# A change to a kernel

A Trainium2 kernel in raw Bass. Each change is traced through the code before it is run; then its result is given, and at the end why.

## The inputs

From the reference program:

~~~python
kernel_name = 'mk_xattn_ffn_d1_seqx_r4_41db5a'
~~~

The reference program's inputs, by name, type and shape:

~~~text
x: float32 [8, 256, 256]
ctx_1024: float32 [8, 120, 256]
mask_SxS2_bk1: bool [256, 120]
mask_BxS2_bf0: bool [8, 120]
L0_xattn_Wq: float32 [256, 256]
L0_xattn_bq: float32 [256]
L0_xattn_Wk: float32 [256, 256]
L0_xattn_bk: float32 [256]
L0_xattn_Wv: float32 [256, 256]
L0_xattn_bv: float32 [256]
L0_xattn_Wo: float32 [256, 256]
L0_xattn_bo: float32 [256]
L0_ffn_router_w: float32 [256, 8]
L0_ffn_router_b: float32 [8]
L0_ffn_expert_w: float32 [8, 256, 256]
L0_ffn_expert_b: float32 [8, 256]
~~~

## The kernel

This version passes the check below. Parts that the changes do not touch are left out, as marked.

~~~python
from contextlib import ExitStack
import concourse.bass as bass
from concourse import mybir
F32 = mybir.dt.float32
F32R = mybir.dt.float32r
BF16 = mybir.dt.bfloat16
U8 = mybir.dt.uint8
U32 = mybir.dt.uint32
I32 = mybir.dt.int32
ALU = mybir.AluOpType
ACT = mybir.ActivationFunctionType
AX_X = mybir.AxisListType.X
P = 128
BIG = float(2 ** 100)
EPS = 1e-5
def xattn_moe_kernel(nc, x, ctx_in, masks_in, pads_in, Wq, Wk, Wv, Wo, bq_bk, bv, bo,
                     router_w, router_b, expert_w, expert_b, out):
    B, T, D = x.shape
    S = 120
    Q = 30
    E = router_w.shape[1]
    H = 16
    DK = D // H
    SCALE = 1.0 / float(DK) ** 0.5
    KC = D // P
    TH = T // P
    G = 4
    NQ = H // G
    NP = TH * 2
    NF = 8
    NT = B * TH
    NJ = S // Q
    FB = (0, 5, B)
    NSP = [(FB[p + 1] - FB[p]) * TH for p in range(2)]
    NBP = [n + E - 1 for n in NSP]
    NB = sum(NBP)
    HR = 20
    CW = D + 4
    C_GATE, C_ID, C_MEAN, C_DEV = D, D + 1, D + 2, D + 3
    NS = max(NSP)
    CAPR = P + NS * P
    U0 = CAPR // P
    es = ExitStack()
    bias_d = nc.dram_tensor("expert_bias_parts", [2, E, D], F32).ap()
    rows_d = [nc.dram_tensor(f"rows_by_expert_{p}", [E * CAPR, CW], F32).ap() for p in range(2)]
    out_rows = out.rearrange("b t d -> (b t) d")
    with es:
        def sb(name, shape, dt=F32):
            return es.enter_context(nc.sbuf_tensor(name, shape, dt))
        def sem(name):
            return es.enter_context(nc.semaphore(name))
# ... lines 52 to 141 left out
        ps = [es.enter_context(nc.psum_tensor(f"ps{i}", [P, 512], F32)) for i in range(4)]
        two = [es.enter_context(nc.psum_tensor(f"two{i}", [P, 2, 512], F32)) for i in range(2)]
        TR, PJ, OV = ps[0], ps[1], ps[3]
        SC = [two[r // 2][:, r % 2, :] for r in range(4)]
        RT = ps[2]
# ... lines 147 to 150 left out
        def tile_row(r):
            return slice(32 * r, 32 * r + 32)
        def keys_of(ap):
            return ap.rearrange("p (j q) -> p j q", j=NJ)[:, :, 0:Q]
        NCONST = 19
        NLATE = 12
        S_ = {}
        def s(name):
            if name not in S_:
                S_[name] = sem(name)
            return S_[name]
        for n in ("d_w0 d_w1 d_w2 d_w3 d_e d_bqk d_mk d_kp d_bv d_bias d_z0 d_z1 d_c0 d_c1 d_sc0 d_sc1 d_ebs d_ebp "
                  "c_pool c_nm c_late c_ebp c_warm c_dve c_va v_bv a_T a_mk a_kbH a_kbL "
                  "g_r1 g_r2 p_xT p_q p_k p_v p_st p_pv p_mx p_T p_ot p_on p_op p_hT p_lg "
                  "v_kp a_xT a_qH a_kH a_exp a_oT a_hT a_hn a_le "
                  "v_ve1 v_xn v_qL v_kL v_va v_mx v_on v_x1 v_ve2 v_nb v_lc v_oh "
                  "a_ov v_bo p_rk v_slot v_be a_eb v_eb p_bT a_bT a_ob p_by v_by "
                  "dve").split() + [f"d_x{b}" for b in range(B)] + [f"d_hb{i}" for i in range(HR)] + [f"d_o{i}" for i in range(HR)]:
            s(n)
        block = es.enter_context(nc.Block())
        ITER = range(-1, B)
        def phase(b):
            return int(b >= FB[1])
        def phase_of_block(j):
            return int(j >= NBP[0])
        def place_in_cum(t):
            return t + phase(t // TH)
        def hidden_bank(b):
            return PJk if B - 3 <= b < B - 1 else TRk
        TURN = [SC[0][:, 0:D], SC[1][:, 0:D]]
        PROD = [SC[2][:, 0:D], SC[3][:, 0:D], OV[:, 0:D]]
        def tiles(b):
            return slice(TH * b, TH * b + TH)
        @block.sync
        def _(sp):
            def load(b):
                sp.dma_start(xr[:, tiles(b), 0:D], x[b].rearrange("(h p) d -> p h d", p=P)).then_inc(s(f"d_x{b}"), 16)
            load(0)
            sp.dma_start(ctxs[:, 0, :, :], ctx_in[:, 0, :, :]).then_inc(s("d_c0"), 16)
            sp.dma_start(bqk[:, :, :], bq_bk).then_inc(s("d_bqk"), 16)
            sp.dma_start(am8[:, :], masks_in).then_inc(s("d_mk"), 16)
            load(1)
            sp.wait_ge(s("c_pool"), 1)
            for r in range(NP):
                sp.dma_start(kp8[32 * r + Q:32 * r + Q + 1, :, :], pads_in).then_inc(s("d_kp"), 16)
            sp.dma_start(bv_b[:, :], bv.partition_broadcast(P)).then_inc(s("d_bv"), 16)
            sp.dma_start(rb_b[:, :], router_b.partition_broadcast(P)).then_inc(s("d_bias"), 16)
            sp.dma_start(eb[:, :], expert_b).then_inc(s("d_bias"), 16)
            sp.dma_start(r_nat[:, :, :], router_w.rearrange("(k p) e -> p k e", p=P)).then_inc(s("d_bias"), 16)
            sp.dma_start(bo_b[:, :], bo.partition_broadcast(P)).then_inc(s("d_bias"), 16)
            sp.wait_ge(s("d_w2"), 16)
            for b in range(2, B):
                load(b)
            for k in range(KC):
                sp.dma_start(ew[:, k, :, :], expert_w.rearrange("e (k p) d -> k p e d", p=P)[k]).then_inc(s("d_e"), 16)
            sp.wait_ge(s("c_dve"), 2)
            zeros = zer[:, :].unsqueeze(1).to_broadcast([P, E, CW])
            sp.dma_start(rows_d[0].rearrange("(e r) d -> r e d", e=E)[0:P], zeros).then_inc(s("d_z0"), 16)
            sp.wait_ge(s("a_eb"), 1)
            sp.wait_ge(s("v_eb"), 1)
            sp.dma_start(bias_d.rearrange("n e d -> e n d"), ebs[:, :, :].bitcast(F32)).then_inc(s("d_ebs"), 16)
            sp.wait_ge(s("d_ebs"), 16)
            sp.wait_ge(s("c_ebp"), 2 + E // 2)
            for n in range(2):
                sp.dma_start(ebp[n:n + 1, :, :].bitcast(F32), bias_d[n:n + 1]).then_inc(s("d_ebp"), 16)
            sp.dma_start(rows_d[1].rearrange("(e r) d -> r e d", e=E)[0:P], zeros).then_inc(s("d_z1"), 16)
            rows = {}
            def load_addresses(p, n):
                some = range(n, min(n + 4, NBP[p]))
                _, values = nc.values_load_multi_w_load_instructions(
                    ra[0:1, p, some.start:some.stop], (mybir.EngineType.SP,), min_val=0, max_val=E * CAPR - P,
                    skip_runtime_bounds_check_because="a block starts at most CAPR - P rows into its expert's range")
                rows.update(zip(some, values))
            def load_block(j):
                p = phase_of_block(j)
                n = j - NBP[0] * p
                if n % 4 == 0 and n:
                    load_addresses(p, n)
                if j >= HR:
                    sp.wait_ge(s(f"d_o{j % HR}"), 16 * (j // HR))
                sp.dma_start(hb[:, j % HR, :], rows_d[p][bass.ds(rows[n], P), :]).then_inc(s(f"d_hb{j % HR}"), 16)
            for p in range(2):
                sp.wait_ge(s("v_be"), 2 * p + 1)
                load_addresses(p, 0)
                sp.wait_ge(s(f"d_z{p}"), 16)
                sp.wait_ge(s(f"d_sc{p}"), 16 * NSP[p])
                for j in range(NBP[p]):
                    load_block(NBP[0] * p + j)
            for i in range(HR):
                sp.wait_ge(s(f"d_o{i}"), 16 * len([j for j in range(NB) if j % HR == i]))
        @block.gpsimd
        def _(pool):
# ... lines 243 to 267 left out
            for e in range(2):
                pool.tensor_copy(keys_of(msel[:, e, :]),
                                 idq[:, e:e + 1].unsqueeze(2).to_broadcast([P, NJ, Q])).then_inc(c, 1)
            def late_constants():
                n = s("c_late")
                pool.iota(iota8[:, :], pattern=[[1, E]], base=0, channel_multiplier=0,
                          allow_small_or_imprecise_dtypes=True).then_inc(n, 1)
                pool.memset(utri[:, :], 1.0).then_inc(n, 1)
                pool.memset(tri8[:, :, :], 1.0).then_inc(n, 1)
                pool.memset(onesb[:, :], 1.0).then_inc(n, 1)
                pool.iota(j128[:, :, :], pattern=[[CAPR, E], [P, NS]], base=P, channel_multiplier=0,
                          allow_small_or_imprecise_dtypes=True).then_inc(n, 1)
                pool.iota(jrow[:, :], pattern=[[P, NBP[0]]], base=0, channel_multiplier=0,
                          allow_small_or_imprecise_dtypes=True).then_inc(n, 1)
                pool.iota(jblk[:, :], pattern=[[1, NBP[0]]], base=0, channel_multiplier=0,
                          allow_small_or_imprecise_dtypes=True).then_inc(n, 1)
                for p in range(2):
                    pool.iota(cum[:, TH * FB[p] + p, :], pattern=[[U0, E]], base=1, channel_multiplier=0,
                              allow_small_or_imprecise_dtypes=True).then_inc(n, 1)
                pool.iota(xr[:, :, C_ID].bitcast(I32), pattern=[[P, NT]], base=0, channel_multiplier=1).then_inc(n, 1)
                pool.wait_ge(n, NLATE - 2)
                pool.affine_select(out=utri[:, :], in_=utri[:, :], compare_op=ALU.is_gt, fill=0.0,
                                   base=0, pattern=[[1, P]], channel_multiplier=-1).then_inc(n, 1)
                pool.affine_select(out=tri8[:, :, :], in_=tri8[:, :, :], compare_op=ALU.is_ge, fill=0.0,
                                   base=0, pattern=[[1, E], [-1, E]], channel_multiplier=0).then_inc(n, 1)
            def bias_operands():
                n = s("c_ebp")
                pool.memset(oner[:, :].bitcast(F32), 0.0).then_inc(n, 1)
                for e in range(0, E, 2):
                    pool.memset(ebp[:, e:e + 2, :].bitcast(F32), 0.0).then_inc(n, 1)
                pool.wait_ge(n, 1)
                pool.memset(oner[0:2, :].bitcast(F32), 1.0).then_inc(n, 1)
            def rsqrt1(b):
                pool.wait_ge(s("v_ve1"), b + 1)
                if b >= 1:
                    pool.wait_ge(s("v_xn"), b)
                pool.tensor_tensor(rs1[:, :], ve1[:, :], mhalf[:, :], ALU.pow).then_inc(s("g_r1"), 1)
            def rsqrt2(b):
                pool.wait_ge(s("v_ve2"), b + 1)
                pool.tensor_tensor(rs2[:, tiles(b)], ve2[:, :], mhalf[:, :], ALU.pow).then_inc(s("g_r2"), 1)
            def scatter(b):
                p = phase(b)
                if b == FB[p]:
                    pool.wait_ge(s(f"d_z{p}"), 16)
                    pool.wait_ge(s("c_late"), NLATE)
                pool.wait_ge(s("v_slot"), b + 1)
                for t in range(TH * b, TH * b + TH):
                    pool.indirect_dma_start(rows_d[p], bass.IndirectOffsetOnAxis(ap=slot[:, t:t + 1], axis=0),
                                            xr[:, t, :], None).then_inc(s(f"d_sc{p}"), 16)
            def store_block(j):
                pool.wait_ge(s("v_by"), j + 1)
                pool.indirect_dma_start(out_rows, bass.IndirectOffsetOnAxis(
                    ap=hb[:, j % HR, C_ID:C_ID + 1].bitcast(U32), axis=0), ob[:, j % HR, :], None,
                    bounds_check=B * T - 1, oob_is_err=False).then_inc(s(f"d_o{j % HR}"), 16)
            rsqrt1(0)
            pool.memset(nm[:, :, :, :, :], 0.0).then_inc(s("c_nm"), 1)
            rsqrt1(1)
            for i in ITER:
                A, C = i + 2, i - 1
                if i == -1:
                    late_constants()
                if A + 1 < B:
                    rsqrt1(A + 1)
                if 0 <= i - 3:
                    if i < B - 1:
                        pool.wait_ge(s("p_st"), 2 * NP * (i + 1))
                    scatter(i - 3)
                if i == 1:
                    bias_operands()
                if 0 <= C < B:
                    rsqrt2(C)
            scatter(B - 3)
            store_block(0)
            rsqrt2(B - 1)
            for j in range(1, 4):
                store_block(j)
            scatter(B - 2)
            store_block(4)
            scatter(B - 1)
            for j in range(5, NB):
                store_block(j)
        RT_LG = RT[:, 256:256 + TH * E].rearrange("p (h e) -> p h e", h=TH)
        RT_RK = RT[:, 272:272 + TH * E].rearrange("p (h e) -> p h e", h=TH)
        RT_TOT = RT[:, 288:288 + E]
        RTb = RT[:, 0:KC * T // 2].bitcast(BF16).rearrange("p (c t) -> p c t", c=KC)
        @block.tensor
        def _(pe):
            def three(out_ap, l, r):
                n = 0
                for k in range(KC):
                    for a, c in ((l[0], r[0]), (l[0], r[1]), (l[1], r[0])):
                        n += 1
                        t = pe.matmul(out_ap, a(k), c(k), start=(n == 1), stop=(n == 3 * KC))
                return t
            def turn4(bank, src):
                for k in range(KC):
                    for h in range(TH):
                        t = pe.transpose(bank[:, k, h * P:(h + 1) * P], src(h, k), identf[:, :])
                return t
            def full(out_ap, l, r):
                for k in range(KC):
                    t = pe.matmul(out_ap, l(k), r(k), start=(k == 0), stop=(k == KC - 1))
                return t
            def a_keys(b):
                if b == 0:
                    pe.wait_ge(s("d_w1"), 16)
                pe.wait_ge(s("d_c1") if b else s("d_c0"), 16)
                for m in range(KC):
                    t = full(TR[:, m * S:(m + 1) * S], lambda k: w_nat[:, 1, k, m * P:(m + 1) * P],
                             lambda k: keys_of(ctxs[:, b, k, :]))
                t.then_inc(s("p_k"), 1)
            def a_values(b):
                if b == 0:
                    pe.wait_ge(s("d_w2"), 16)
                read("v_kL", b)
                full(TR[:, 0:D], lambda k: ctxs[:, b, k, :], lambda k: w_nat[:, 2, k, :]).then_inc(s("p_v"), 1)
            def a_x_turn(b):
                pe.wait_ge(s("v_xn"), b + 1)
                turn4(PJk, lambda h, k: xn[:, h, k * P:(k + 1) * P]).then_inc(s("p_xT"), 1)
            def a_queries(b):
                pe.wait_ge(s("a_xT"), b + 1)
                if b == 0:
                    pe.wait_ge(s("d_w0"), 16)
                for m in range(KC):
                    t = full(PJk[:, m, :], lambda k: w_nat[:, 0, k, m * P:(m + 1) * P], lambda k: xT[:, k, :])
                t.then_inc(s("p_q"), 1)
            def mx(b, h):
                if h == 0:
                    if b == 0:
                        pe.wait_ge(s("a_mk"), 3)
                    pe.wait_ge(s("v_kp"), 1 if b < 2 else 2)
                for g in range(NP // 2):
                    pair = (2 * g, 2 * g + 1)
                    if b >= 1:
                        pe.wait_ge(s("a_exp"), NP * (b - 1) + NP // 2 * h + g + 1)
                    elif h == 1:
                        pe.wait_ge(s("v_mx"), g + 1)
                    for j in range(NJ):
                        for r in pair:
                            pe.matmul(SC[r][:, 0:G * S].rearrange("p (g s) -> p g s", g=G)[:, :, j * Q:(j + 1) * Q],
                                      am[tile_row(r), j, h * P:(h + 1) * P],
                                      idb[tile_row(r), b, j * Q:(j + 1) * Q].unsqueeze(1).to_broadcast([32, G, Q]),
                                      start=(j == 0), stop=False)
                    if h == 0 and g == 0:
                        pe.wait_ge(s("a_kbH"), b + 1)
                        pe.wait_ge(s("a_qH"), KC * (b + 1))
                    for c in range(KC):
                        for r in pair:
                            t = pe.matmul(SC[r][:, c * 2 * S:(c + 1) * 2 * S], qH[tile_row(r), b % 3, c, h * P:(h + 1) * P],
# ... lines 417 to 458 left out
            def c_out_turn(b):
                pe.wait_ge(s("a_ov"), 2 * b + 2)
                for h, bank in ((1, PJ), (0, TR)):
                    if h == 0:
                        read("v_va", b + 3)
                    else:
                        read("v_x1", b - 1)
                        read("v_qL", b + 2)
                    for g in range(H // G):
                        t = pe.transpose(bank[:, g * P:(g + 1) * P], ou[:, g, h * P:(h + 1) * P], identf[:, :])
                    t.then_inc(s("p_ot"), 1)
            def c_norm_turn(b):
                pe.wait_ge(s("v_on"), TH * (b + 1))
                turn4(TRk, lambda h, k: on[:, h, k * P:(k + 1) * P]).then_inc(s("p_on"), 1)
            def c_project(b):
                pe.wait_ge(s("a_oT"), b + 1)
                if b == 0:
                    pe.wait_ge(s("d_w3"), 16)
                for h in range(TH):
                    for k in range(KC):
                        t = pe.matmul(PJk[:, h, :], oT[:, k, h * P:(h + 1) * P], w_nat[:, 3, k, :],
                                      start=(k == 0), stop=(k == KC - 1))
                t.then_inc(s("p_op"), 1)
            def c_hidden_turn(b):
                pe.wait_ge(s("a_hn"), b + 1)
                turn4(hidden_bank(b), lambda h, k: xr[:, TH * b + h, k * P:(k + 1) * P]).then_inc(s("p_hT"), 1)
            def c_logits(b):
                pe.wait_ge(s("a_hT"), b + 1)
                if b == 0:
                    pe.wait_ge(s("d_bias"), 16 * 4)
                if b >= 1:
                    pe.wait_ge(s("v_lc"), b)
                    pe.wait_ge(s("v_slot"), b)
                if b == FB[1]:
                    pe.wait_ge(s("v_be"), 2)
                for h in range(TH):
                    t = full(RT_LG[:, h, :], lambda k: hT[:, k, h * P:(h + 1) * P], lambda k: r_nat[:, k, :])
                t.then_inc(s("p_lg"), 1)
            def r_ranks(b):
                pe.wait_ge(s("v_oh"), b + 1)
                if b == 0:
                    pe.wait_ge(s("c_late"), NLATE)
                if b >= 1:
                    pe.wait_ge(s("v_slot"), b)
                for h in range(TH):
                    t = TH * b + h
                    pe.matmul(RT_RK[:, h, :], utri[:, :], oh[:, t, :], start=True, stop=False)
                    m = pe.matmul(RT_RK[:, h, :], onesb[:, :], cum[:, place_in_cum(t), :], start=False, stop=True)
                if b + 1 in FB:
                    m = pe.matmul(RT_TOT, onesb[:, :], cum[:, place_in_cum(t) + 1, :], start=True, stop=True)
                m.then_inc(s("p_rk"), 1)
            experts = {}
            def block_step(j):
                if j < NB:
                    p = phase_of_block(j)
                    n = j - NBP[0] * p
                    if n == 0:
                        pe.wait_ge(s("v_be"), 2 * p + 2)
                    if n % 4 == 0:
                        some = range(n, min(n + 4, NBP[p]))
                        _, values = nc.values_load_multi_w_load_instructions(
                            be[0:1, p, some.start:some.stop], (mybir.EngineType.PE,), min_val=0, max_val=E - 1,
                            skip_runtime_bounds_check_because="DVE takes the minimum with E - 1")
                        experts.update((NBP[0] * p + a, v) for a, v in zip(some, values))
                    pe.wait_ge(s(f"d_hb{j % HR}"), 16 * (j // HR + 1))
                    if j == 0:
                        pe.wait_ge(s("v_mx"), NP * B)
                        pe.wait_ge(s("a_exp"), NP * B)
                    if j >= 2:
                        pe.wait_ge(s("a_bT"), j - 1)
                    for k in range(KC):
                        t = pe.transpose(TURN[j % 2][:, k * P:(k + 1) * P],
                                         hb[:, j % HR, k * P:(k + 1) * P], identf[:, :])
                    t.then_inc(s("p_bT"), 1)
                if j >= 2:
                    m = j - 2
                    e = experts.pop(m)
                    pe.wait_ge(s("a_bT"), m + 1)
                    if m == 0:
                        pe.wait_ge(s("d_ebp"), 32)
                        pe.wait_ge(s("c_ebp"), 2 + E // 2)
                        pe.wait_ge(s("d_e"), 16 * KC)
                    if m >= 3:
                        pe.wait_ge(s("v_by"), m - 2)
                    prod = PROD[m % 3].rearrange("p (o d) -> p o d", o=1)
                    pe.matmul(prod, oner[:, :], ebp[:, bass.ds(e, 1), :], start=True, stop=False)
                    for k in range(KC):
                        t = pe.matmul(prod, bT[:, m % 3, k, :], ew[:, k, bass.ds(e, 1), :], start=False, stop=(k == KC - 1))
                    t.then_inc(s("p_by"), 1)
            def read(name, b, per=1):
                if 0 <= b < B:
                    pe.wait_ge(s(name), per * (b + 1))
# ... lines 551 to 553 left out
            pe.wait_ge(s("c_warm"), 1)
            keep_warm(9)
            a_keys(0)
            keep_warm(4)
            pe.wait_ge(s("c_pool"), NCONST)
            a_x_turn(0)
            keep_warm(3)
            a_queries(0)
            a_values(0)
            for i in ITER:
                A, M, C, R = i + 2, i + 1, i - 1, i - 2
                isA, isM, isS, isC, isR = (0 <= n < B for n in (A, M, i, C, R))
                for f in range(NF):
                    if f == 0:
                        if isS:
                            st(i, 0)
                        if i == -1:
                            mx(M, 0)
                            read("v_va", M)
                            a_keys(A)
                    if f == 1:
                        if isA and i >= 0:
                            a_values(A)
                        if isC:
                            c_out_turn(C)
                    if f == 2:
                        if isM and i >= 0:
                            mx(M, 0)
                    if f == 3:
                        if isS:
                            pv(i, 0)
                            pv(i, 1)
                        if isR:
                            pe.wait_ge(s("v_on"), TH * C + 2)
                            c_hidden_turn(R)
                        if i == B - 1:
                            c_norm_turn(C)
                        if isA:
                            if isC:
                                pe.wait_ge(s("v_on"), TH * C + 1)
                            read("v_qL", M)
                            a_x_turn(A)
                    if f == 4:
                        if isS:
                            st(i, 1)
                        if i == -1:
                            mx(M, 1)
                            a_values(A)
                    if f == 5:
                        if isC:
                            if isR:
                                pe.wait_ge(s("a_hT"), R + 1)
                            if i < B - 1:
                                c_norm_turn(C)
                            else:
                                c_project(C)
                        if isR and i < B - 1:
                            c_logits(R)
                        if isA:
                            a_queries(A)
                    if f == 6:
                        if isM and i >= 0:
                            mx(M, 1)
                    if f == 7:
                        if isS:
                            pv(i, 2)
                            pv(i, 3)
                        if isC and i < B - 1:
                            read("v_qL", A)
                            c_project(C)
                        if i == B - 1:
                            c_logits(R)
                        if i == 0:
                            read("v_va", A)
                            a_keys(A + 1)
                            keep_warm(4, RT)
                        if isM:
                            read("v_slot", R - 1)
                            turn_max(M)
                        if A + 1 < B and i:
                            read("v_va", A)
                            a_keys(A + 1)
                        if isR and i < B - 1:
                            if isM:
                                pe.wait_ge(s("a_T"), M + 1)
                            r_ranks(R)
            c_out_turn(B - 1)
            block_step(0)
            block_step(1)
            c_norm_turn(B - 1)
            c_hidden_turn(B - 2)
            r_ranks(B - 3)
            block_step(2)
            pe.wait_ge(s("a_hT"), B - 1)
            c_project(B - 1)
            block_step(3)
            c_logits(B - 2)
            block_step(4)
            block_step(5)
            r_ranks(B - 2)
            c_hidden_turn(B - 1)
            block_step(6)
            c_logits(B - 1)
            block_step(7)
            block_step(8)
            r_ranks(B - 1)
            for j in range(9, NB + 2):
                block_step(j)
        @block.scalar
        def _(act):
            def block_copy(m):
                act.wait_ge(s("p_bT"), m + 1)
                if m >= 3:
                    act.wait_ge(s("p_by"), m - 2)
                act.activation(bT[:, m % 3, :, :], TURN[m % 2], ACT.Copy).then_inc(s("a_bT"), 1)
            def block_residual(m):
                if m >= HR:
                    act.wait_ge(s(f"d_o{m % HR}"), 16 * (m // HR))
                row = hb[:, m % HR, :]
                act.activation(ob[:, m % HR, :], row[:, 0:D], ACT.Identity, scale=row[:, C_DEV:C_DEV + 1],
                               bias=row[:, C_MEAN:C_MEAN + 1]).then_inc(s("a_ob"), 1)
            def block_step(j):
                if j < NB:
                    block_copy(j)
                if j >= 1:
                    block_residual(j - 1)
            def exp(b, e):
                for g in range(NP // 2):
                    act.wait_ge(s("p_st"), 2 * NP * b + NP * e + 2 * g + 2)
                    if b or e:
                        act.wait_ge(s("p_pv"), NQ * b + 2 * e - 1 + g)
                    act.activation(pr[:, 2 * g:2 * g + 2, :, :], two[g][:, :, :], ACT.Exp, scale=SCALE,
                                   bias=kpf[:, b:b + 1]).then_inc(s("a_exp"), 1)
            def out_copy(b, half):
                act.wait_ge(s("p_pv"), 4 * b + 2 * half + 2)
                if b >= 1:
                    act.wait_ge(s("p_ot"), TH * b)
                act.activation(ou[:, 2 * half:2 * half + 2, :], OVg, ACT.Copy).then_inc(s("a_ov"), 1)
            def keys_high(b):
                act.wait_ge(s("p_k"), b + 1)
                if b >= 1:
                    act.wait_ge(s("v_kL"), b)
                    act.wait_ge(s("a_kbH"), b)
                for m in range(KC):
                    act.activation(kH[:, m, :], TR[:, m * S:(m + 1) * S], ACT.Identity,
                                   bias=bqk[:, 1, m:m + 1]).then_inc(s("a_kH"), 1)
            def x_high(b):
                act.wait_ge(s("p_xT"), b + 1)
                if b >= 1:
                    act.wait_ge(s("p_q"), b)
                act.activation(xT[:, :, :], PJ[:, :], ACT.Copy).then_inc(s("a_xT"), 1)
            def queries_high(b):
                act.wait_ge(s("p_q"), b + 1)
                for m in range(KC):
                    act.activation(qH[:, b % 3, m, :], PJk[:, m, :], ACT.Identity,
                                   bias=bqk[:, 0, m:m + 1]).then_inc(s("a_qH"), 1)
            def gate_exp(b):
                act.wait_ge(s("v_lc"), b + 1)
                act.activation(le[:, :, :], lc[:, :, :], ACT.Exp).then_inc(s("a_le"), 1)
            def norm_high(b):
                act.wait_ge(s("p_on"), b + 1)
                if b >= 1:
                    act.wait_ge(s("p_op"), b)
                act.activation(oT[:, :, :], TR[:, :], ACT.Copy).then_inc(s("a_oT"), 1)
            def hidden_high(b):
                act.wait_ge(s("p_hT"), b + 1)
                if b >= 1:
                    act.wait_ge(s("p_lg"), b)
                act.activation(hT[:, :, :], hidden_bank(b), ACT.Copy).then_inc(s("a_hT"), 1)
            def max_copy(b):
                act.wait_ge(s("p_T"), b + 1)
                act.activation(tX[:, b % 2, :, :], RTb, ACT.Copy).then_inc(s("a_T"), 1)
            def hidden(b):
                act.wait_ge(s("v_nb"), b + 1)
                for h in range(TH):
                    t = TH * b + h
                    a = act.activation(xr[:, t, 0:D], xr[:, t, 0:D], ACT.Identity, scale=rs2[:, t:t + 1],
                                       bias=nb2[:, t:t + 1])
                a.then_inc(s("a_hn"), 1)
# ... lines 733 to 745 left out
                    act.wait_ge(s("c_dve"), 4)
                for e in range(2):
                    a = act.activation(kbH[:, b % 3, :, e, :].rearrange("p k (j q) -> p k j q", j=NJ)[:, :, :, 0:Q],
                                       kH[:, :, :].rearrange("p k (j q) -> p k j q", j=NJ).bitcast(F32), ACT.Copy,
                                       scale=ind[:, e:e + 1])
                a.then_inc(s("a_kbH"), 1)
            def keys_masked_low(b):
                act.wait_ge(s("v_kL"), b + 1)
                for e in range(2):
                    a = act.activation(kbL[:, b % 3, :, e, :].rearrange("p k (j q) -> p k j q", j=NJ)[:, :, :, 0:Q],
                                       kL[:, b % 2, :, :].rearrange("p k (j q) -> p k j q", j=NJ), ACT.Copy,
                                       scale=ind[:, e:e + 1])
                a.then_inc(s("a_kbL"), 1)
            def split_expert_bias():
                act.wait_ge(s("d_bias"), 16 * 4)
                act.activation(ebs[:, 0, :], eb[:, :], ACT.Copy).then_inc(s("a_eb"), 1)
            act.dma_start(w_nat[:, 1, :, :], Wk).then_inc(s("d_w1"), 16)
            act.dma_start(w_nat[:, 0, :, :], Wq).then_inc(s("d_w0"), 16)
            act.wait_ge(s("c_warm"), 1)
            act.activation(lc[:, 0, 0:1], warm[:, 0:1], ACT.Exp)
            act.wait_ge(s("d_c0"), 16)
            act.dma_start(w_nat[:, 2, :, :], Wv).then_inc(s("d_w2"), 16)
            act.dma_start(ctxs[:, 1:B, :, :], ctx_in[:, 1:B, :, :]).then_inc(s("d_c1"), 16)
            act.dma_start(w_nat[:, 3, :, :], Wo).then_inc(s("d_w3"), 16)
            act.wait_ge(s("d_bqk"), 16)
            keys_high(0)
            x_high(0)
            masks()
            keys_masked_high(0)
            queries_high(0)
            keys_masked_low(0)
            for i in ITER:
                A, M, C, R = i + 2, i + 1, i - 1, i - 2
                isA, isM, isS, isC, isR = (0 <= n < B for n in (A, M, i, C, R))
                for f in range(NF):
                    if f == 0:
                        if i == -1:
                            keys_high(A)
                        if isS:
                            exp(i, 0)
                    if f == 1:
                        if isR:
                            hidden(R)
                    if f == 2:
                        if isA and i >= 0:
                            keys_masked_high(A)
                    if f == 3:
                        if isS:
                            out_copy(i, 0)
                        if isR:
                            hidden_high(R)
                        if i == B - 1:
                            norm_high(C)
                        if isA:
                            x_high(A)
                        if i == -1:
                            keys_masked_high(A)
                    if f == 4:
                        if isS:
                            exp(i, 1)
                    if f == 5:
                        if isR and i < B - 1:
                            gate_exp(R)
                        if isC and i < B - 1:
                            norm_high(C)
                        if isA:
                            queries_high(A)
                    if f == 7:
                        if isS:
                            out_copy(i, 1)
                        if i == B - 1:
                            gate_exp(R)
                        if i == -1:
                            max_copy(M)
                        if isA:
                            keys_masked_low(A)
                        if isM and i >= 0:
                            max_copy(M)
                        if A + 1 < B:
                            keys_high(A + 1)
                        if i == 0:
                            split_expert_bias()
            block_step(0)
            block_step(1)
            hidden(B - 2)
            norm_high(B - 1)
            hidden_high(B - 2)
            block_step(2)
            block_step(3)
            block_step(4)
            hidden(B - 1)
            gate_exp(B - 2)
            block_step(5)
            hidden_high(B - 1)
            block_step(6)
            block_step(7)
            gate_exp(B - 1)
            for j in range(8, NB + 1):
                block_step(j)
        @block.vector
        def _(v):
            cnt = [0]
            def link(ins):
                cnt[0] += 1
                ins.then_inc(s("dve"), 1)
                v.wait_ge(s("dve"), cnt[0])
            v.memset(warm[:, :], 1.0).then_inc(s("c_warm"), 1)
            v.memset(zer[:, :], 0.0).then_inc(s("c_dve"), 1)
            v.wait_ge(s("c_dve"), 1)
            v.memset(zer[:, C_ID:C_ID + 1].bitcast(U32), 2 * B * T).then_inc(s("c_dve"), 1)
            v.memset(done[:, :, 0:1], 1.0).then_inc(s("c_dve"), 1)
            def ln_stats(b, stt, mvt, vet, name):
                for h in range(TH):
                    i = v.bn_stats(stt[:, h, :], xr[:, TH * b + h, 0:D])
                link(i)
                for h in range(TH):
                    i = v.bn_aggr(mvt[:, h, :], stt[:, h, :])
                link(i)
                v.tensor_scalar(vet[:, :], mvt[:, :, 1], EPS, None, ALU.add).then_inc(s(name), 1)
            def ln1_stats(b):
                v.wait_ge(s(f"d_x{b}"), 16)
                if b >= 1:
                    v.wait_ge(s("g_r1"), b)
                    v.wait_ge(s("v_xn"), b)
                ln_stats(b, st1, mv1, ve1, "v_ve1")
            def ln1_apply(b):
                v.wait_ge(s("g_r1"), b + 1)
                if b >= 1:
                    v.wait_ge(s("p_xT"), b)
                for h in range(TH):
                    i = v.tensor_scalar(xn[:, h, :], xr[:, TH * b + h, 0:D], mv1[:, h, 0:1], rs1[:, h:h + 1],
                                        ALU.subtract, ALU.mult)
                i.then_inc(s("v_xn"), 1)
            def output_bias(b):
                if b == 0:
                    v.wait_ge(s("d_bias"), 16 * 4)
                v.wait_ge(s("v_xn"), b + 1)
                v.tensor_tensor(xr[:, tiles(b), 0:D], xr[:, tiles(b), 0:D],
                                bo_b[:, :].unsqueeze(1).to_broadcast([P, TH, D]), ALU.add).then_inc(s("v_bo"), 1)
            def keys_low(bn):
                v.wait_ge(s("a_kH"), KC * (bn + 1))
                if bn >= 2:
                    v.wait_ge(s("a_kbL"), bn - 1)
                for m in range(KC):
                    i = v.scalar_tensor_tensor(out=kL[:, bn % 2, m, :], in0=TR[:, m * S:(m + 1) * S],
                                               scalar=bqk[:, 1, m:m + 1], in1=kH[:, m, :].bitcast(F32),
                                               op0=ALU.add, op1=ALU.subtract)
                i.then_inc(s("v_kL"), 1)
            def padded_keys(lo, hi):
                v.tensor_tensor(idb[:, lo:hi, :].rearrange("p b (j q) -> p (b j) q", j=NJ),
                                kp8[:, lo:hi, :].rearrange("p b (j q) -> p (b j) q", j=NJ),
                                idq[:, 0:Q].unsqueeze(1).to_broadcast([P, (hi - lo) * NJ, Q]), ALU.add).then_inc(s("v_kp"), 1)
            def keys_of_a_batch():
                v.tensor_reduce(keys_in[:, :], idq[:, 0:Q], AX_X, ALU.add).then_inc(s("c_va"), 1)
                v.wait_ge(s("c_va"), 1)
                v.tensor_copy(va[:, :, :, 1, :].rearrange("p n h d -> p (n h) d"),
                              keys_in[:, 0:1].unsqueeze(2).to_broadcast([P, 3 * H, DK])).then_inc(s("c_va"), 1)
                v.wait_ge(s("d_bv"), 16)
                v.tensor_scalar(bv_b[:, :], bv_b[:, :], keys_in[:, 0:1], None, ALU.mult).then_inc(s("v_bv"), 1)
                v.wait_ge(s("v_bv"), 1)
            def values(bn):
                v.wait_ge(s("p_v"), bn + 1)
                if bn >= 3:
                    v.wait_ge(s("p_pv"), NQ * (bn - 2))
                v.tensor_tensor(va[:, bn % 3, :, 0, :], TR[:, 0:D].rearrange("p (h d) -> p h d", h=H),
                                bv_b[:, :].rearrange("p (h d) -> p h d", h=H), ALU.add).then_inc(s("v_va"), 1)
            def empty_rows(b):
                v.wait_ge(s("v_mx"), NP * (b + 1))
                link(v.tensor_scalar(mg[:, :], nm[:, b % 2, :, 0, 0], BIG / 2, None, ALU.is_lt))
                link(v.reciprocal(mr[:, :], mg[:, :]))
                link(v.tensor_tensor(nanf[:, b % 2, :], mg[:, :], mr[:, :], ALU.mult))
            def queries_low(bn):
# ... lines 918 to 924 left out
                i.then_inc(s("v_qL"), 1)
            def route_logits(b):
                v.wait_ge(s("p_lg"), b + 1)
                link(v.tensor_tensor(lg[:, :, :], RT_LG,
                                     rb_b[:, :].unsqueeze(1).to_broadcast([P, TH, E]), ALU.add))
                for h in range(TH):
                    i = v.max(mx8[:, h, :], lg[:, h, :])
                link(i)
                v.tensor_tensor(lc[:, :, :], lg[:, :, :], mx8[:, :, 0:1].to_broadcast([P, TH, E]),
                                ALU.subtract).then_inc(s("v_lc"), 1)
                for h in range(TH):
                    i = v.max_index(ix8[:, h, :], mx8[:, h, :], lg[:, h, :])
                link(i)
                link(v.tensor_scalar(ixf[:, :], ix8[:, :, 0], float(E - 1), None, ALU.min))
            def route_choice(b):
                for h in range(TH):
                    i = v.tensor_scalar(oh[:, TH * b + h, :], iota8[:, :], ixf[:, h:h + 1], None, ALU.is_equal)
                link(i)
                for h in range(TH):
                    t = TH * b + h
                    c = place_in_cum(t)
                    i = v.tensor_tensor(cum[:, c + 1, :], cum[:, c, :], oh[:, t, :], ALU.add)
                    if h == 0:
                        link(i)
                i.then_inc(s("v_oh"), 1)
                v.wait_ge(s("a_le"), b + 1)
                link(v.tensor_reduce(sm[:, :], le[:, :, :], AX_X, ALU.add))
                v.reciprocal(xr[:, tiles(b), C_GATE], sm[:, :])
            def slots(b):
                v.wait_ge(s("p_rk"), b + 1)
                link(v.tensor_tensor(rk[:, :, :], RT_RK, oh[:, tiles(b), :], ALU.mult))
                v.tensor_reduce(slot[:, tiles(b)], rk[:, :, :], AX_X, ALU.max).then_inc(s("v_slot"), 1)
            def block_counts(p):
                if p == 0:
                    v.wait_ge(s("a_T"), B)
                link(v.tensor_copy(tot[:, :], RT_TOT))
                link(v.tensor_tensor(cmpn[:, :, :], tot[:, :].unsqueeze(2).to_broadcast([P, E, NS]), j128[:, :, :], ALU.is_gt))
                link(v.tensor_reduce(nblk[:, :], cmpn[:, :, :], AX_X, ALU.add))
                link(v.tensor_tensor(trin[:, :, :], tri8[:, :, :], nblk[:, :].unsqueeze(1).to_broadcast([P, E, E]), ALU.mult))
                link(v.tensor_reduce(endb[:, :], trin[:, :, :], AX_X, ALU.add))
# ... lines 965 to 976 left out
            def block_experts(p):
                n = NBP[p]
                link(v.tensor_reduce(bef[:, 0:n], done[:, 0:n, 1:E + 1], AX_X, ALU.add))
                v.tensor_scalar(be[:, p, 0:n], bef[:, 0:n], float(E - 1), None, ALU.min).then_inc(s("v_be"), 1)
# ... lines 981 to 990 left out
            def normalise(b):
                if b >= 1:
                    v.wait_ge(s("p_on"), b)
                o4 = [bank[:, :].rearrange("p (n z d) -> p n z d", n=H, z=2) for bank in (TR, PJ)]
                for n, h in enumerate((1, 0)):
                    v.wait_ge(s("p_ot"), TH * b + n + 1)
                    link(v.reciprocal(rd[:, h, :], o4[h][:, :, 1, 0]))
                    v.scalar_tensor_tensor(out=on[:, h, :].rearrange("p (n d) -> p n d", n=H), in0=o4[h][:, :, 0, :],
                                           scalar=nanf[:, b % 2, h:h + 1],
                                           in1=rd[:, h, :].unsqueeze(2).to_broadcast([P, H, DK]),
                                           op0=ALU.mult, op1=ALU.mult).then_inc(s("v_on"), 1)
            def residual(b):
                v.wait_ge(s("p_op"), b + 1)
                v.wait_ge(s("v_bo"), b + 1)
                v.tensor_tensor(xr[:, tiles(b), 0:D], xr[:, tiles(b), 0:D], PJk, ALU.add).then_inc(s("v_x1"), 1)
                v.wait_ge(s("v_x1"), b + 1)
                if b >= 1:
                    v.wait_ge(s("v_nb"), b)
                ln_stats(b, st2, xr[:, tiles(b), C_MEAN:C_MEAN + 2], ve2, "v_ve2")
            def hidden_offset(b):
                v.wait_ge(s("g_r2"), b + 1)
                v.tensor_tensor(xr[:, tiles(b), C_DEV], ve2[:, :], rs2[:, tiles(b)], ALU.mult)
                v.scalar_tensor_tensor(out=nb2[:, tiles(b)], in0=xr[:, tiles(b), C_MEAN], scalar=-1.0, in1=rs2[:, tiles(b)],
                                       op0=ALU.mult, op1=ALU.mult).then_inc(s("v_nb"), 1)
# ... lines 1015 to 1019 left out
            def block_step(j):
                if j >= 2:
                    block_out(j - 2)
# ... lines 1023 to 1026 left out
            v.wait_ge(s("d_bqk"), 16)
            keys_low(0)
            ln1_stats(1)
            v.wait_ge(s("d_kp"), 16 * NP)
            padded_keys(0, 2)
            keys_of_a_batch()
            queries_low(0)
            values(0)
            ln1_apply(1)
            for i in ITER:
                A, M, C, R = i + 2, i + 1, i - 1, i - 2
                isA, isM, isS, isC, isR = (0 <= n < B for n in (A, M, i, C, R))
                for f in range(NF):
                    if f == 0:
                        if i == -1:
                            maxima(M, 0)
                            keys_low(A)
                        if 0 <= R - 1:
                            slots(R - 1)
                        if isR:
                            hidden_offset(R)
                    if f == 1:
                        if isA and i >= 0:
                            values(A)
                        if isC:
                            normalise(C)
                        if i == B - 1:
                            block_counts(0)
                            block_rows(0)
                            block_experts(0)
                    if f == 2:
                        if isM and i >= 0:
                            maxima(M, 0)
                    if f == 4:
                        if i == -1:
                            maxima(M, 1)
                            values(A)
                        if isS:
                            output_bias(i)
                        if A + 1 < B:
                            ln1_stats(A + 1)
                    if f == 5:
                        if isR and i < B - 1:
                            if R == 0:
                                v.wait_ge(s("c_late"), NLATE)
                            route_logits(R)
                        if A + 1 < B:
                            ln1_apply(A + 1)
                        if isA and i:
                            queries_low(A)
                    if f == 6:
                        if isM and i >= 0:
                            maxima(M, 1)
                        if i == 0:
                            queries_low(A)
                    if f == 7:
                        if isR and i < B - 1:
                            route_choice(R)
                        if isC:
                            residual(C)
                        if i == B - 1:
                            route_logits(R)
                        if A + 1 < B:
                            keys_low(A + 1)
                        if isM:
                            empty_rows(M)
                        if i == 0:
                            padded_keys(2, B)
                            v.wait_ge(s("a_eb"), 1)
                            v.tensor_tensor(ebs[:, 1, :], eb[:, :], ebs[:, 0, :].bitcast(F32),
                                            ALU.subtract).then_inc(s("v_eb"), 1)
            normalise(B - 1)
            hidden_offset(B - 2)
            route_choice(B - 3)
            slots(B - 3)
            block_step(2)
            residual(B - 1)
            block_step(3)
            hidden_offset(B - 1)
            route_logits(B - 2)
            route_choice(B - 2)
            block_step(4)
            block_step(5)
            slots(B - 2)
            block_step(6)
            route_logits(B - 1)
            block_step(7)
            route_choice(B - 1)
            block_step(8)
            slots(B - 1)
            block_step(9)
            block_counts(1)
            block_step(10)
            block_rows(1)
            block_step(11)
            block_step(12)
            block_experts(1)
            for j in range(13, NB + 2):
                block_step(j)
_OUTS = [((8, 256, 256), 'float32')]
def _tiles(a):
    return a.reshape(a.shape[0] // P, P, -1).transpose(1, 0, 2)
def _layouts(np, inputs):
    i = {n.replace("L0_xattn_", "").replace("L0_ffn_", ""): np.asarray(a) for n, a in inputs.items()}
    D, H = i["Wq"].shape[0], 16
    DK = D // H
    heads = [4 * (2 * e + r // 2) + 2 * (r % 2) + c for c in range(2) for r in range(4) for e in range(2)]
    rows = [DK * h + d for h in heads for d in range(DK)]
    ctx = i["ctx_1024"].transpose(2, 0, 1)
    B, S = ctx.shape[1:]
    NJ, Q = 4, 30
    ctx = ctx.reshape(D // P, P, B, NJ, Q).transpose(1, 2, 0, 3, 4)
    ctx = np.concatenate([ctx, np.zeros_like(ctx[..., 0:2])], -1).reshape(P, B, D // P, P)
    T = i["mask_SxS2_bk1"].shape[0]
    attn = np.zeros((4, 32, NJ, T), np.uint8)
    attn[:, 0:Q] = i["mask_SxS2_bk1"].T.reshape(NJ, Q, T).transpose(1, 0, 2)
    keys = np.zeros((NJ, 32, B), np.uint8)
    keys[:, 0:Q] = i["mask_BxS2_bf0"].T.reshape(NJ, Q, B)
    pads = np.asarray(i["mask_BxS2_bf0"], np.uint8).reshape(1, B, S)
    biases = np.stack([_tiles(i[n][rows].reshape(-1, 1))[:, :, 0] for n in ("bq", "bk")], 1)
    return {"x": i["x"], "ctx": ctx, "masks": np.concatenate([attn.reshape(P, -1), keys.reshape(P, B)], 1), "pads": pads, "Wq": _tiles(i["Wq"].T[:, rows]),
            "Wk": _tiles(i["Wk"].T[:, rows]), "Wv": _tiles(i["Wv"].T), "Wo": _tiles(i["Wo"].T), "bq_bk": biases,
            "bv": i["bv"], "bo": i["bo"], "router_w": i["router_w"], "router_b": i["router_b"],
            "expert_w": i["expert_w"], "expert_b": i["expert_b"]}
def kernel(**inputs):
    import numpy as _np
    import concourse.bacc as _bacc
    from concourse import mybir as _mybir
    from concourse.bass_utils import run_bass_kernel_spmd as _run
    nc = _bacc.Bacc("TRN2", target_bir_lowering=False, num_devices=1)
    arrays, args = {}, []
    for name, a in _layouts(_np, inputs).items():
        a = _np.ascontiguousarray(a)
        arrays[f"in_{name}_dram"] = a
        args.append(nc.dram_tensor(f"in_{name}_dram", a.shape, _mybir.dt.from_np(a.dtype), kind="ExternalInput").ap())
    for i, (shape, dtype) in enumerate(_OUTS):
        dt = _mybir.dt.from_np(_np.dtype(dtype))
        args.append(nc.dram_tensor(f"out_{i}_dram", shape, dt, kind="ExternalOutput").ap())
    xattn_moe_kernel(nc, *args)
    r = _run(nc, [arrays], core_ids=[0])
    return r.results[0]["out_0_dram"]
~~~

## The check

Each version is built for the chip and then run in the instruction-level simulator with its race detector on. The run must end, and the outputs must be finite and agree with the reference within bounds. A version can fail by a data race, a semaphore race, a deadlock, NaN or inf, wrong values, a read of memory that it has not written, or a refusal by the build. The simulator fills memory that was never written with NaN and refuses most reads of bytes that still belong to an earlier tile. The race detector takes semaphore waits and drains, with what follows from them, as order. Queue order serves between TensorE's matmuls and transposes, except in the row-tile case below; on another engine it does not order a compute instruction's write after an earlier compute instruction's read, whatever the distance. It also counts as data races, when nothing orders them, two engines on one PSUM bank and 32-partition quadrant, reads included; two matmuls from different row tiles of one tiling mode into one bank and quadrant; and two Pool instructions in which different Q7 cores both read or both write the same 16 partitions, the cores being counted from each operand's start partition. A wait on an engine's compute instruction covers its earlier compute instructions. Most reads of SBUF or PSUM bytes last written under another tensor's name are refused, padding included.

## Change 1, to the kernel above

~~~diff
--- before.py
+++ after.py
@@ -336,12 +336,13 @@
                     bias_operands()
                 if 0 <= C < B:
                     rsqrt2(C)
+            store_block(0)
+            store_block(1)
             scatter(B - 3)
-            store_block(0)
             rsqrt2(B - 1)
-            for j in range(1, 4):
-                store_block(j)
+            store_block(2)
             scatter(B - 2)
+            store_block(3)
             store_block(4)
             scatter(B - 1)
             for j in range(5, NB):
@@ -622,6 +623,8 @@
                             read("v_qL", A)
                             c_project(C)
                         if i == B - 1:
+                            block_step(0)
+                            block_step(1)
                             c_logits(R)
                         if i == 0:
                             read("v_va", A)
@@ -638,26 +641,25 @@
                                 pe.wait_ge(s("a_T"), M + 1)
                             r_ranks(R)
             c_out_turn(B - 1)
-            block_step(0)
-            block_step(1)
+            block_step(2)
+            c_hidden_turn(B - 2)
             c_norm_turn(B - 1)
-            c_hidden_turn(B - 2)
+            block_step(3)
             r_ranks(B - 3)
-            block_step(2)
             pe.wait_ge(s("a_hT"), B - 1)
             c_project(B - 1)
-            block_step(3)
+            block_step(4)
             c_logits(B - 2)
-            block_step(4)
             block_step(5)
+            block_step(6)
             r_ranks(B - 2)
             c_hidden_turn(B - 1)
-            block_step(6)
+            block_step(7)
             c_logits(B - 1)
-            block_step(7)
             block_step(8)
+            block_step(9)
             r_ranks(B - 1)
-            for j in range(9, NB + 2):
+            for j in range(10, NB + 2):
                 block_step(j)
         @block.scalar
         def _(act):
@@ -814,6 +816,8 @@
                         if isS:
                             out_copy(i, 1)
                         if i == B - 1:
+                            block_step(0)
+                            block_step(1)
                             gate_exp(R)
                         if i == -1:
                             max_copy(M)
@@ -825,22 +829,21 @@
                             keys_high(A + 1)
                         if i == 0:
                             split_expert_bias()
-            block_step(0)
-            block_step(1)
             hidden(B - 2)
+            block_step(2)
+            hidden_high(B - 2)
             norm_high(B - 1)
-            hidden_high(B - 2)
-            block_step(2)
             block_step(3)
             block_step(4)
+            block_step(5)
+            gate_exp(B - 2)
             hidden(B - 1)
-            gate_exp(B - 2)
-            block_step(5)
+            block_step(6)
             hidden_high(B - 1)
-            block_step(6)
             block_step(7)
+            block_step(8)
             gate_exp(B - 1)
-            for j in range(8, NB + 1):
+            for j in range(9, NB + 1):
                 block_step(j)
         @block.vector
         def _(v):
@@ -1095,33 +1098,34 @@
                             v.wait_ge(s("a_eb"), 1)
                             v.tensor_tensor(ebs[:, 1, :], eb[:, :], ebs[:, 0, :].bitcast(F32),
                                             ALU.subtract).then_inc(s("v_eb"), 1)
+            hidden_offset(B - 2)
             normalise(B - 1)
-            hidden_offset(B - 2)
+            block_step(2)
             route_choice(B - 3)
+            block_step(3)
             slots(B - 3)
-            block_step(2)
             residual(B - 1)
-            block_step(3)
+            block_step(4)
+            route_logits(B - 2)
             hidden_offset(B - 1)
-            route_logits(B - 2)
             route_choice(B - 2)
-            block_step(4)
             block_step(5)
             slots(B - 2)
             block_step(6)
+            block_step(7)
             route_logits(B - 1)
-            block_step(7)
+            block_step(8)
             route_choice(B - 1)
-            block_step(8)
+            block_step(9)
             slots(B - 1)
-            block_step(9)
+            block_step(10)
             block_counts(1)
-            block_step(10)
+            block_step(11)
             block_rows(1)
-            block_step(11)
             block_step(12)
+            block_step(13)
             block_experts(1)
-            for j in range(13, NB + 2):
+            for j in range(14, NB + 2):
                 block_step(j)
 _OUTS = [((8, 256, 256), 'float32')]
 def _tiles(a):
~~~

### Trace

**Step 1. The diff.**
- Pool tail: stores 0 and 1 now precede `scatter(B - 3)`, store 2 precedes `scatter(B - 2)`, and store 3 follows it. Touches `v_by`, `v_slot`, `d_sc1`, `d_o*`, `g_r2`.
- PE, i = B-1, f = 7: `block_step(0)` and `block_step(1)` enter before `c_logits(R)`. Touches the SC[0] and SC[1] banks, `d_hb*`, `p_bT`.
- PE tail: block steps shift one earlier, and `c_hidden_turn(B - 2)` now precedes `c_norm_turn(B - 1)`. Touches PJ, TR, RT, SC[2], SC[3], OV.
- ACT, i = B-1, f = 7: `block_step(0)` and `block_step(1)` come before `gate_exp(R)`. Touches `bT`, `ob`.
- ACT tail: `hidden_high` comes before `norm_high`, `gate_exp(B - 2)` before `hidden(B - 1)`, and steps shift.
- DVE tail: `hidden_offset(B - 2)` now precedes `normalise(B - 1)`. Block steps shift earlier, and `route_logits(B - 2)` precedes `hidden_offset(B - 1)`.

**Step 2. Numbers.** B = 8, TH = 2, KC = 2, NP = 4, FB = (0, 5, 8). With E = 8, NSP = [10, 6], NBP = [17, 13], NB = 30, HR = 20. In the last trip i = 7, C = 6, R = 5.

**Step 3. Can PE block_step(0) be reached at i = 7?** It waits `v_be` >= 2, from `block_experts(0)` on DVE at i = 7, f = 1. That follows `normalise(6)`, fed by PE's `c_out_turn(6)` at f = 1. It waits `d_hb0` >= 16. SP issues that load after `d_sc0` >= 160, which Pool's `scatter(4)` completes at i = 7, using `v_slot` = 5 from DVE f = 0. `v_mx` >= 32 comes from maxima(7, ·), called at i = 6, whose body is left out. `a_exp` >= 32 comes from ACT's `exp(7, 1)` at f = 4. None of these needs `c_logits(5)`, so no cycle appears.

**Step 4. Are the banks free for the earlier steps?** TURN is SC[0] and SC[1]. `pe.wait_ge(s("a_exp"), NP * B)` follows the last exp reads, and the `v_mx` wait covers maxima. PROD[0] and PROD[1] lie in SC[2] and SC[3], under the same waits. PROD[2] is OV, first written for m = 2 in `block_step(4)`. PE has by then passed `a_ov` >= 16 in `c_out_turn(7)`, so `out_copy(7, 1)` has read it.

**Step 5. ACT steps 0 and 1.** `block_copy(0)` and `block_copy(1)` wait `p_bT` 1 and 2, given by PE before `c_logits(5)`. `block_residual(0)` reads hb slot 0, whose load PE waited for before `p_bT`. Then `gate_exp(5)` waits `v_lc` >= 6, which needs `p_lg` = 6. PE issues those logits right after its two steps and does not wait for ACT's copies there. This closes.

**Step 6. Does Pool's order block?** `rsqrt2(6)` is still inside the loop, at C = 6, before any store. DVE's first tail call, `hidden_offset(6)`, therefore gets `g_r2` = 7. Stores 0 and 1 need `v_by` 1 and 2. By the call order, `block_out(0)` and `block_out(1)` come from DVE steps 2 and 3, before `slots(5)`. Neither call site stands behind `scatter(5)`. The body of `block_out` is left out.

**Step 7. PJ around the swapped turns.** `c_out_turn(7)` transposes `ou` into `((1, PJ), (0, TR))`, raising `p_ot` to 15 and 16. DVE's `normalise(7)` reads `o4[1]` from PJ: a reciprocal, a link, then a `scalar_tensor_tensor` that raises `v_on` to 15. It then reads TR and raises `v_on` to 16.
`hidden_bank(6)` is `PJk if B - 3 <= b < B - 1`; 5 <= 6 < 7 selects PJk. The definition of PJk is left out, but `act.activation(xT[:, :, :], PJ[:, :], ACT.Copy)` reads what `turn4(PJk, ...)` wrote, so it is the PJ bank. Thus `c_hidden_turn(6)` overwrites the bank that `normalise(7)` reads.

**Step 8. What orders that overwrite after the DVE read?** Before the change, `c_norm_turn(7)` preceded it with `pe.wait_ge(s("v_on"), TH * (b + 1))`, which is 16. Now that wait comes after. Inside the loop, `c_hidden_turn(R)` has its own `v_on` wait, but the tail call has none. Its only wait is `a_hn` >= 7.

Could `a_hn` carry the order? ACT's `hidden(6)` waits `v_nb` >= 7. That increment is in `hidden_offset(6)`, which DVE now issues before `normalise(7)`. It proves nothing about the later reads. In the old DVE order it came after them.

**Step 9. Could PE's intervening block_step(2) carry it?** Its n = 2 neither reloads addresses nor waits `v_be`. It waits `d_hb2` >= 16, `a_bT` >= 1, and for m = 0 `d_ebp`, `c_ebp` and `d_e`. Load 2 hangs on scatters 0 to 4 and `v_be` = 1. `a_bT` = 1 is ACT's copy of block 0, in the loop. The `v_by` wait needs m >= 3. None of these derives from `normalise(7)`. After `c_out_turn(7)`, PE can reach the PJ write with `v_on` still at 14. The intervening transposes and matmuls only spend time.

The access is a TensorE write against a VectorE read in one bank over the same partitions. The Trainium skill's PSUM page says that this pairing is not arbitrated and raises a collision if simultaneous. It calls for semaphore guarding by bank and quadrant. Program order within each engine supplies no cross-engine edge, so this is a data race.

**Step 10. Rest of the tail.** ACT's `hidden_high(6)` before `norm_high(7)` matches PE's new turn order. PE waits `a_hT` >= 7 before `c_project(7)` rewrites PJ. PE's `c_logits(6)` follows `r_ranks(5)` and waits `v_slot` >= 6, which DVE supplies after `block_step(3)`. `route_logits(6)` follows DVE step 4, whose product PE issues in its step 4, before `c_logits(6)`. `hidden_offset(7)` needs Pool's `rsqrt2(7)`, which comes after `scatter(5)` and needs only `v_slot` = 6 and `v_ve2` = 8, both already issued. ACT reaches `gate_exp(6)` after `block_copy(5)`, whose `p_bT` = 6 PE gives before `r_ranks(6)`. `hidden_bank(7)` is TRk, written after `a_hn` = 8, which follows `residual(7)` and so `normalise(7)`. The printed waits show no cycle.

**Step 11. Forecast.** No printed wait cycle stops the run before the tail. The first expected failure is the unordered PJ pair, `c_hidden_turn(6)` writing against `normalise(7)` reading. The missing order exists on every schedule, so the race detector should report it. Corrupted attention rows for batch 7 would be only a possible later effect. Left-out bodies (`block_out`, `block_rows`) run after or apart from this pair and add no wait on PE.

Verdict before the run: it fails with a data race (chance of passing: 4 in 100).

### Result

The version failed with a data race.

~~~text
PsumBankConflict: PSUM bank conflict (core 0): PE WRITE(ps1) and the earlier DVE READ(ps1) both use PSUM bank 1, partitions 0-31, and nothing orders them: the earlier instruction is DVE instruction #352 and engine PE is only synchronized with DVE instructions through #350.
Prior Instruction I-4590 : DVE TensorScalarPtr wait:S[dve]>=122 out=[dt.float32@on_set+256:[[512, 128], [1, 256]]] in=[dt.float32@ps1_set:[[512, 128], [32, 16], [1, 16]], dt.float32@nanf_set+3:[[4, 128], [1, 1]], dt.float32@rd_set+16:[[32, 128], [1, 16], [0, 16]]] op0=AluOpType.mult reverse0=False op1=AluOpType.mult reverse1=False apply_transpose=False is_tensor_scalar_addr=False is_scalar_tensor_tensor=True is_tensor_tensor_scan=False negate_second_output=False  update:S[v_on]++1
Current Instruction I-2602 :  PE Matmult wait:S[a_hn]>=7 out=[dt.float32@ps1_set:[[512, 128], [1, 128]]] in=[dt.float32@identf_set:[[128, 128], [1, 128]], dt.float32@xr_set+3120:[[4160, 128], [1, 128]]] start_tensor_calc=True stop_tensor_calc=True is_transpose=True tile_size=(128, 128) tile_position=(0, 0) 
~~~

## Trying a fix

Steps 7 and 8 found this fault. `ps1` is PJ; the PE Matmult with `wait:S[a_hn]>=7` opens `c_hidden_turn(6)`, and DVE #352, updating `v_on`, is `normalise(7)`'s first product. PE knows DVE only through #350. A repair can supply `v_on` >= 15 before that turn.

~~~diff
--- before.py
+++ after.py
@@ -643,4 +643,5 @@
             c_out_turn(B - 1)
             block_step(2)
+            pe.wait_ge(s("v_on"), TH * (B - 1) + 1)
             c_hidden_turn(B - 2)
             c_norm_turn(B - 1)
~~~

The count is 2 * 7 + 1 = 15, raised after both PJ reads of `normalise(7)`; the wait covers the earlier reciprocal too. `normalise(7)` needs only `p_ot` 15 and 16 and `p_on` 7, all issued by PE before the wait, so no cycle arises. ACT's later PJ read follows through `p_hT`. `c_hidden_turn(7)` writes TR after `a_oT` = 8, so it needs no such wait. The remaining risk is a left-out body, such as `block_out`, under the shifted steps. Chance of passing: 88 in 100.

The patched version passed the check.

The pass confirms that waiting for 15 orders the PJ reads before the turn. It cures the fault, gives up only that illegal overlap and keeps the reordering; the patched version was not run on a chip. The forecast's "needs only `p_ot` 15 and 16 and `p_on` 7" is false: `normalise(7)` also stands behind `hidden_offset(6)`, which waits `g_r2` >= 7. Pool's `rsqrt2(6)` gives that count inside the loop without the new wait, so there is still no cycle. No other printed place needs mending.

## Why change 1 failed

The checker's bank rule decides: two engines on one PSUM bank and quadrant need an order. The passing kernel had it twice, through the `v_on` >= 16 wait of `c_norm_turn(B - 1)` and through `a_hn`, while `hidden_offset(B - 2)` followed `normalise(B - 1)`. The Trainium skill's PSUM page gives a colliding TensorE write and VectorE read as `PSUM_COLLISION` with mostly wrong read data; a chip would be exposed whenever the accesses overlap, and also when the write lands before the read.

The trace in hindsight. Steps 7 to 9 decided the case, and they hold.

Step 10 is false in "needs only `v_slot` = 6 and `v_ve2` = 8". Pool's `rsqrt2(7)` also stands behind stores 0 and 1, needing `v_by` 1 and 2, and behind `scatter(5)`, which waits `d_z1` >= 16 and `c_late` since 5 = FB[1].

Steps 3 and 6 relied on the left-out bodies of `maxima` and `block_out`, and step 2 assumed E = 8. The patched version's pass settles the deadlock doubts of steps 3, 5, 6 and 10 for the check.

To carry over. When two calls on one engine swap places, list the waits that the later one used to inherit from the earlier, and recheck whether a reordered producer on another engine still follows the accesses to the memory about to be overwritten, which in PSUM means the whole bank and quadrant.
